# A change to a kernel

A Trainium2 kernel in raw Bass. Each change is traced through the code before it is run; then its result is given, and at the end why.

## The kernel

This version passes the check below. Parts that the changes do not touch are left out, as marked.

~~~python
from contextlib import ExitStack
import concourse.bass as bass
from concourse import mybir
FP32 = mybir.dt.float32
INT32 = mybir.dt.int32
ALU = mybir.AluOpType
ACT = mybir.ActivationFunctionType
AX = mybir.AxisListType
P = 128
TILES = 8
SLOTS = 5
RING = 3
WIN = 72
FAR = 2.0 ** 50
NEG = -1e30
SLOPE = 0.2
EPS = 1e-5
CB = 4
def gnn(nc, x, src, dst, edge_attr, w0, att_src, att_dst, bias0, w_pre, b_pre, w1, b1, w2, b2, out):
    N, D = x.shape
    E = src.shape[0]
    GE = P * TILES
    GROUPS = -(-E // GE)
    ROUNDS = (GROUPS - 1) // SLOTS
    LAST = GROUPS - 1
    LAST_P = (E - LAST * GE) // TILES
    assert LAST == ROUNDS * SLOTS and LAST_P * TILES == E - LAST * GE
    D1 = D + 1
    D2 = D + 2
    CN = CB * P
    CHUNKS = -(-N // CN)
    LAST_N = N - (CHUNKS - 1) * CN
    assert LAST_N <= P and CHUNKS % RING == 1
    FULL = N // P
    NP = CHUNKS * CN
    assert NP >= N + WIN
    TG = GROUPS // 2
    assert GROUPS == 2 * TG and TG <= P
    MAXW = -(-(N - 1) // WIN)
    BITS = N.bit_length()
    ctx = ExitStack()
    with ctx:
        def sb(name, shape, dt=FP32):
            return ctx.enter_context(nc.sbuf_tensor(name, shape, dt))
        def sem(name):
            return ctx.enter_context(nc.semaphore(name))
        def sems(name, n):
            return [sem(f"{name}{i}") for i in range(n)]
        table0 = nc.dram_tensor("table0", (N, D2), FP32, kind="Internal").ap()
        table1 = nc.dram_tensor("table1", (N, D), FP32, kind="Internal").ap()
        iota = sb("iota", [P, NP], mybir.dt.int16)
        adst = sb("adst", [P, NP])
        peak = sb("peak", [P, NP])
        acc = sb("acc", [D1, NP])
        x1 = sb("x1", [P, NP // P, D])
# ... lines 56 to 59 left out
        onehot = sb("onehot", [P, SLOTS, TILES * WIN])
# ... lines 61 to 73 left out
        ident = sb("ident", [P, P])
# ... lines 75 to 88 left out
        xs = sb("xs", [P, RING, CB * D])
        colw = sb("colw", [D1, RING, CN])
        colv = sb("colv", [D1, RING, CN])
        zcol = sb("zcol", [P, RING, CN])
        rowt = sb("rowt", [P, RING, CB * D2])
# ... lines 94 to 103 left out
        low = sb("low", [TG, 2])
# ... lines 105 to 107 left out
        extra = sb("extra", [TG, 2])
        line = sb("line", [1, 2, GROUPS])
        upto = sb("upto", [1, GROUPS])
        run = sb("run", [1, GROUPS])
        win_tab = sb("win_tab", [1, 3, GROUPS], INT32)
        flat = onehot[0:1, :, :].rearrange("p s n -> p (s n)")
        flat_n = (CHUNKS - 1) * GROUPS
        begun = flat[:, 0:flat_n].rearrange("p (c g) -> p c g", g=GROUPS)
        ready = flat[:, flat_n:flat_n + (ROUNDS + 1) * (CHUNKS - 1)].rearrange("p (r c) -> p r c", c=CHUNKS - 1)
        since = sb("since", [1, CHUNKS - 1])
        ready_n = sb("ready_n", [1, ROUNDS + 1])
        due_tab = sb("due_tab", [1, 2, ROUNDS + 1], INT32)
        bank = [ctx.enter_context(nc.psum_tensor(f"bank{i}", [P, 512], FP32)) for i in range(8)]
        s_xa = sem("s_xa")
        s_xb = sem("s_xb")
        s_w0 = sem("s_w0")
        s_w = sem("s_w")
        s_turn = sem("s_turn")
        s_bias = sem("s_bias")
        s_dsts = sem("s_dsts")
        s_const = sem("s_const")
        s_fill = sem("s_fill")
        s_prep = sem("s_prep")
        s_prepc = sem("s_prepc")
        s_line = sem("s_line")
        s_tab0 = sem("s_tab0")
        s_tab = sem("s_tab")
        s_mark = sem("s_mark")
        s_v = sem("s_v")
        a_x = sem("a_x")
        a_t = sem("a_t")
        a_tc = sem("a_tc")
        a_row = sem("a_row")
        a_rowc = sem("a_rowc")
        a_keep = sem("a_keep")
        a_st = sems("a_st", RING)
        a_free = sem("a_free")
        a_col = sem("a_col")
        a_colc = sem("a_colc")
        a_h = sem("a_h")
        a_hc = sem("a_hc")
        a_peak = sem("a_peak")
# ... lines 150 to 177 left out
            def __init__(self, n):
                self.src = sems(f"e{n}_src", SLOTS)
                self.dst = sems(f"e{n}_dst", SLOTS)
                self.attr = sems(f"e{n}_attr", SLOTS)
                self.rows = sems(f"e{n}_rows", SLOTS)
                self.go = sem(f"e{n}_go")
                self.free = sem(f"e{n}_free")
                self.pad = sem(f"e{n}_pad")
                self.acc = sem(f"e{n}_acc")
                self.v = sem(f"e{n}_v")
        class Top:
            def __init__(self, n):
                self.top = sem(f"{n}_top")
                self.topt = sem(f"{n}_topt")
                self.away = sem(f"{n}_away")
                self.diag = sem(f"{n}_diag")
                self.topb = sem(f"{n}_topb")
                self.score = sem(f"{n}_score")
                self.w = sem(f"{n}_w")
# ... lines 197 to 203 left out
        p_topb, px_topb = bank[1][:, 0:WIN], bank[4][:, 0:WIN]
        p_acc0, px_acc0 = bank[2][0:D1, 0:WIN], bank[5][0:D1, 0:WIN]
        p_node, p_node2 = bank[6], bank[7]
        p_acc1, px_acc1 = [bank[i][0:D, 0:WIN] for i in range(SLOTS)], bank[5][0:D, 0:WIN]
        assert SLOTS <= 5
        def by_tile(t):
            return t.rearrange("p (j n) -> p j n", j=TILES)
        def rows0(u):
            return rows[:, u, :].rearrange("p (j d) -> p j d", j=TILES)
        def rows1(u):
            return rows[:, u, 0:TILES * D].rearrange("p (j d) -> p j d", j=TILES)
        def over_tiles(t):
            return t[:, None, :].broadcast_to([P, TILES, WIN])
        def over_window(t):
            return t[:, :, None].broadcast_to([P, TILES, WIN])
        def by_block(t, w=D):
            return t[:, 0:CB * w].rearrange("p (b d) -> p b d", d=w)
        def columns(c):
            return bass.ds(c * CN, CN)
        def groups(eng, body, after_round=None):
            with eng.Fori(0, ROUNDS) as it:
                for u in range(SLOTS):
                    body(it * SLOTS + u, it, u)
                if after_round:
                    after_round(it)
            return body(LAST, ROUNDS, 0)
        chunk_regs = {}
        def due(eng, k, body):
            n = eng.value_load(due_tab[0:1, 0, bass.ds(k, 1)], min_val=0, max_val=CHUNKS - 1)
            with eng.If(n > 0):
                first = eng.value_load(due_tab[0:1, 1, bass.ds(k, 1)], min_val=0, max_val=CHUNKS - 2)
                if eng not in chunk_regs:
                    chunk_regs[eng] = eng.alloc_register("chunk")
                chunk_reg = chunk_regs[eng]
                eng.reg_mov(chunk_reg, first)
                with eng.Fori(0, n):
                    body(eng.snap(chunk_reg, min_val=0, max_val=CHUNKS - 2))
                    eng.reg_add(chunk_reg, chunk_reg, 1)
        def rest(eng, body):
            due(eng, ROUNDS, body)
            body(CHUNKS - 1, 1)
        def nodes(c, blocks):
            return bass.ds(c * CN, blocks * P)
        def chunks(eng, *stages, enter=None):
            most = max(lead for lead, _ in stages)
            rounds = (CHUNKS - most) // RING
            def peeled(t):
                for lead, body in stages:
                    if 0 <= t + lead < CHUNKS:
                        body(t + lead, (t + lead) % RING)
            for t in range(-most, 0):
                peeled(t)
            if enter:
                enter()
            with eng.Fori(0, rounds) as it:
                for u in range(RING):
                    for lead, body in stages:
                        body(it * RING + (u + lead), (u + lead) % RING)
            for t in range(rounds * RING, CHUNKS):
                peeled(t)
        class Steps:
            def __init__(self, eng, s, base, most):
                self.eng, self.s, self.base, self.n, self.most = eng, s, base, 0, most
            def step(self, ins):
                self.n += 1
                assert self.n <= self.most
                ins.then_inc(self.s, 1)
            def wait(self, n=None):
                self.eng.wait_ge(self.s, self.base + (n or self.n))
            def link(self, ins):
                self.step(ins)
                self.wait()
            def done(self):
                assert self.n == self.most
        block = ctx.enter_context(nc.Block())
        @block.sync
        def _(sp):
            part = 2 * CB
            sp.dma_start(w0x[0:D, 0:D], w0).then_inc(s_w0, 16)
            sp.dma_start(att[:, 0:1], att_src.rearrange("(d a) -> d a", a=1)).then_inc(s_w0, 16)
            sp.dma_start(att[:, 1:2], att_dst.rearrange("(d a) -> d a", a=1)).then_inc(s_w0, 16)
            sp.dma_start(x1[:, 0:part, :], x[0:part * P, :].rearrange("(b p) d -> p b d", p=P)).then_inc(s_xa, 16)
            sp.wait_ge(s_fill, 1)
            sp.dma_start(x1[:, part:FULL, :], x[part * P:FULL * P, :].rearrange("(b p) d -> p b d", p=P))\
                .then_inc(s_xb, 16)
            sp.dma_start(x1[0:N - FULL * P, FULL, :], x[FULL * P:N, :]).then_inc(s_xb, 16)
            sp.dma_start(w_prex[0:D, :], w_pre).then_inc(s_w, 16)
            sp.dma_start(w_prex[D:D1, :], b_pre.rearrange("(a d) -> a d", a=1)).then_inc(s_w, 16)
            sp.dma_start(w1s[:, :], w1).then_inc(s_w, 16)
            sp.dma_start(w2s[:, :], w2).then_inc(s_w, 16)
            sp.dma_start(b1s[:, :], b1.rearrange("(d a) -> d a", a=1)).then_inc(s_w, 16)
            sp.dma_start(b2s[:, :], b2.rearrange("(d a) -> d a", a=1)).then_inc(s_w, 16)
            sp.wait_ge(s_turn, 1)
            sp.dma_start(turn_b[D:D1, 0:D], bias0.rearrange("(a d) -> a d", a=1)).then_inc(s_bias, 16)
            def store_table():
                sp.sem_inc(a_free, RING)
                with sp.Fori(0, CHUNKS // RING) as it:
                    for u in range(RING):
                        c = it * RING + u
                        sp.wait_ge(a_rowc, c + 1)
                        sp.dma_start(table0[bass.ds(c * CN, CN), :].rearrange("(b p) d -> p b d", p=P),
                                     by_block(rowt[:, u, :], D2)).then_inc(a_st[u], 16)
                        sp.wait_ge(a_st[u], 16 * (it + 1))
                        sp.sem_inc(a_free, 1)
                sp.wait_ge(a_rowc, CHUNKS)
                sp.dma_start(table0[(CHUNKS - 1) * CN:N, :], rowt[0:LAST_N, 0, 0:D2]).then_inc(a_st[0], 16)
                sp.wait_ge(a_st[0], 16 * (CHUNKS // RING + 1))
            def load_edges(e, attrs):
                def body(g, it, u):
                    n = LAST_P * TILES if g is LAST else GE
                    m = n // TILES
                    sp.wait_ge(e.free, g + 1)
                    sp.dma_start(src_i[0:m, u, :], src[bass.ds(g * GE, n)].rearrange("(p j) -> p j", j=TILES))\
                        .then_inc(e.src[u], 16)
                    if g is LAST:
                        sp.dma_start(dst_i[:, u, :], no_node[:, :]).then_inc(e.pad, 16)
                        sp.wait_ge(e.pad, 16)
                    sp.dma_start(dst_i[0:m, u, :], dst[bass.ds(g * GE, n)].rearrange("(p j) -> p j", j=TILES))\
                        .then_inc(e.dst[u], 16)
                    if attrs:
                        sp.dma_start(attr[0:m, u, :],
                                     edge_attr[bass.ds(g * GE, n), :].rearrange("(p j) d -> p (j d)", j=TILES))\
                            .then_inc(e.attr[u], 16)
                return body
            store_table()
            groups(sp, load_edges(e0, False))
            sp.wait_ge(e0.free, GROUPS + SLOTS)
            groups(sp, load_edges(e1, True))
        @block.gpsimd
        def _(pool):
            pool.memset(ident[:, :], 0.0).then_inc(s_const, 1)
            pool.wait_ge(s_const, 1)
            pool.affine_select(out=ident[:, :], in_=ident[:, :], compare_op=ALU.not_equal, fill=1.0,
                               base=0, pattern=[[-1, P]], channel_multiplier=1).then_inc(s_const, 1)
            pool.iota(steps_i[:, :], pattern=[[WIN, MAXW]], base=WIN, channel_multiplier=0).then_inc(s_const, 1)
            pool.iota(iota[:, :], pattern=[[1, NP]], base=0, channel_multiplier=0).then_inc(s_const, 1)
            def gather(e, table, width):
                def body(g, it, u):
                    pool.wait_ge(e.src[u], 16 * (it + 1))
                    pool.sem_inc(e.go, 1)
                    for j in range(TILES):
                        pool.indirect_dma_start(rows[:, u, j * width:(j + 1) * width], None, table,
                                                bass.IndirectOffsetOnAxis(ap=src_i[:, u, j:j + 1], axis=0))\
                            .then_inc(e.rows[u], 16)
                return body
            pool.wait_ge(a_st[0], 16 * (CHUNKS // RING + 1))
            for u in range(1, RING):
                pool.wait_ge(a_st[u], 16 * (CHUNKS // RING))
            groups(pool, gather(e0, table0, D2))
            pool.wait_ge(m_st, 16 * CHUNKS)
            groups(pool, gather(e1, table1, D))
        @block.scalar
        def _(act):
            act.dma_start(dsts[:, 0, :], dst[0:TG * GE].rearrange("(p e) -> p e", e=GE)).then_inc(s_dsts, 16)
            act.dma_start(dsts[0:TG - 1, 1, :], dst[TG * GE:LAST * GE].rearrange("(p e) -> p e", e=GE))\
                .then_inc(s_dsts, 16)
# ... lines 360 to 364 left out
            act.dma_start(dsts[TG - 1:TG, 1, tail:GE].rearrange("p (a b) -> p a b", b=rep),
                          dst[E - rep:E].rearrange("(p a b) -> p a b", p=1, a=1)
                          .broadcast_to([1, (GE - tail) // rep, rep])).then_inc(s_dsts, 16)
            def turned(c, u):
                act.wait_ge(a_t, c + 1)
                act.activation(colw[0:D, u, :], bank[u][0:D, :], ACT.Copy).then_inc(a_tc, 1)
            def columns0(c, u):
                act.wait_ge(a_h, c + 1)
                act.activation(acc[0:D, columns(c)], bank[6][0:D, :], ACT.Copy).then_inc(a_hc, 1)
                act.wait_ge(a_col, c + 1)
                act.activation(adst[:, columns(c)], bank[u][:, :], ACT.Copy)
                act.activation(zcol[:, u, :], bank[3 + u][:, :], ACT.Copy, scale=SLOPE).then_inc(a_colc, 1)
            act.wait_ge(s_fill, 2)
            act.sem_inc(a_hc, 1)
            chunks(act, (0, turned))
            chunks(act, (0, columns0))
            def away(g, it, u):
                first = act.value_load(win_tab[0:1, 0, bass.ds(g, 1)], min_val=0, max_val=(MAXW + 1) << BITS)
                act.reg_alu(act_lo, first, (1 << BITS) - 1, ALU.bitwise_and)
                lo = act.snap(act_lo, min_val=0, max_val=N - 1)
                act.wait_ge(e0.dst[u], 16 * (it + 1))
                act.activation(far_dst[:, u, :], dst_i[:, u, :], ACT.Copy, scale=-FAR).then_inc(e0_far, 1)
                act.wait_ge(e0_far, g + 1)
                for j in range(TILES):
                    last = act.activation(by_tile(onehot[:, u, :])[:, j, :], iota[:, bass.ds(lo, WIN)], ACT.Square,
                                          scale=FAR, bias=far_dst[:, u, j:j + 1])
                last.then_inc(t0.away, 1)
# ... lines 392 to 423 left out
            def store(dram, c, blocks):
                if blocks == CB:
                    return act.dma_start(dram[bass.ds(c * CN, CN), :].rearrange("(b p) d -> p b d", p=P),
                                         by_block(rowt[:, 0, :]))
                return act.dma_start(dram[c * CN:N, :], rowt[0:LAST_N, 0, 0:D])
# ... lines 429 to 432 left out
            def final(c, blocks=CB):
                act.wait_ge(f_y1, c + 1)
                act.activation(colw[0:D, 0, 0:blocks * P], p_node[0:D, 0:blocks * P], ACT.Gelu, bias=b1s[:, 0:1])\
                    .then_inc(f_g1, 1)
                act.wait_ge(f_y2, c + 1)
                act.activation(colv[0:D, 0, 0:blocks * P], p_node2[0:D, 0:blocks * P], ACT.Gelu, bias=b2s[:, 0:1])\
                    .then_inc(f_g2, 1)
                act.wait_ge(f_var, c + 1)
                act.activation(var[:, 1, 0:blocks], var[:, 0, 0:blocks], ACT.Sqrt).then_inc(f_dev, 1)
                act.wait_ge(f_o, c + 1)
                store(out, c, blocks).then_inc(f_st, 16)
                act.wait_ge(f_st, 16 * (c + 1))
# ... lines 445 to 447 left out
        @block.tensor
        def _(pe):
            pe.wait_ge(s_w0, 16 * 3)
            pe.wait_ge(s_const, 4)
            pe.wait_ge(s_fill, 2)
            pe.transpose(bank[7][0:D, 0:D], w0x[0:D, 0:D], ident[0:D, 0:D]).then_inc(s_prep, 1)
            pe.wait_ge(s_prepc, 1)
            pe.matmul(bank[7][0:D, 128:130], w0t[:, :], att[:, :], start=True, stop=True).then_inc(s_prep, 1)
            pe.wait_ge(s_prepc, 2)
            def turn(c, u):
                pe.wait_ge(a_x, c + 1)
                for b in range(CB):
                    last = pe.transpose(bank[u][0:D, b * P:(b + 1) * P], xs[:, u, b * D:(b + 1) * D], ident[:, :])
                last.then_inc(a_t, 1)
            def project(c, u):
                pe.wait_ge(a_tc, c + 1)
                for b in range(CB):
                    last = pe.matmul(bank[3 + u][:, b * D2:(b + 1) * D2], colw[:, u, b * P:(b + 1) * P], w0x[:, :],
                                     start=True, stop=True)
                last.then_inc(a_row, 1)
            chunks(pe, (1, turn), (0, project))
            pe.wait_ge(s_tab0, 1)
            for k in range(2):
                pe.matmul(bank[7][0:1, k * TG:(k + 1) * TG], low[:, k:k + 1], ident[0:TG, 0:TG], start=True, stop=True)
                last = pe.matmul(bank[7][0:1, GROUPS + k * TG:GROUPS + (k + 1) * TG], extra[:, k:k + 1],
                                 ident[0:TG, 0:TG], start=True, stop=True)
            last.then_inc(s_line, 1)
            def by_column(c, u):
                xt = peak[0:D, columns(c)]
                pe.wait_ge(a_peak, c + 1)
                pe.wait_ge(a_hc, c + 1)
                pe.matmul(bank[6][0:D, :], w0x[0:D, 0:D], xt, start=True, stop=True).then_inc(a_h, 1)
                pe.matmul(bank[u][:, :], w0dst[:, :], xt, start=True, stop=True)
                pe.matmul(bank[3 + u][:, :], w0both[:, :], xt, start=True, stop=True).then_inc(a_col, 1)
            pe.wait_ge(a_rowc, CHUNKS)
            pe.wait_ge(a_keep, CHUNKS)
            chunks(pe, (0, by_column))
            pe.wait_ge(a_peak, CHUNKS + RING)
            pe.matmul(p_acc0, zeros[:, 0:D1], zeros[:, 0:WIN], start=True, stop=True).then_inc(e0.acc, 1)
            pe.wait_ge(s_tab, 2)
            def spread_top(t, top_t, topb, n):
                pe.wait_ge(t.top, n)
                pe.transpose(top_t, top[:, :], ident[:, :]).then_inc(t.topt, 1)
                pe.wait_ge(t.diag, n)
                pe.matmul(topb, ones[0:WIN, :], top_diag[:, :], start=True, stop=True).then_inc(t.topb, 1)
            def window_sum(total, weights, u, tiles):
                for j in tiles:
                    last = pe.matmul(total, rows0(u)[:, j, 0:D1], by_tile(weights)[:, j, :],
                                     start=j == 0, stop=j == TILES - 1)
                return last
# ... lines 498 to 534 left out
            def window1(total, hot, u, counted):
                for j in range(TILES):
                    last = pe.matmul(total, rows1(u)[:, j, :], by_tile(hot)[:, j, :],
                                     start=j == 0, stop=j == TILES - 1)
                last.then_inc(counted, 1)
            def gather_sum(g, it, u):
                pe.wait_ge(e1_hot, g + 1)
                pe.wait_ge(e1_msg, g + 1)
                window1(p_acc1[u], onehot[:, u, :], u, e1.acc)
                further = pe.value_load(win_tab[0:1, 1, bass.ds(g, 1)], min_val=0, max_val=MAXW)
                with pe.If(further > 0):
                    before = pe.value_load(win_tab[0:1, 2, bass.ds(g, 1)], min_val=0, max_val=GROUPS * MAXW)
                    with pe.Fori(0, further) as k:
                        pe.wait_ge(x1_hot, before + k + 1)
                        window1(px_acc1, onehot_x[:, :], u, x1_acc)
            def final(c, blocks=CB):
                pe.wait_ge(f_go, c + 1)
                pe.matmul(p_node[0:D, 0:blocks * P], w1s[:, :], acc[0:D, nodes(c, blocks)], start=True, stop=True)\
                    .then_inc(f_y1, 1)
                pe.wait_ge(f_g1, c + 1)
                pe.matmul(p_node2[0:D, 0:blocks * P], w2s[:, :], colw[0:D, 0, 0:blocks * P], start=True, stop=True)\
                    .then_inc(f_y2, 1)
                pe.wait_ge(f_s, c + 1)
                for b in range(blocks):
                    last = pe.transpose(p_node[:, b * D:(b + 1) * D], colv[0:D, 0, b * P:(b + 1) * P],
                                        ident[0:D, 0:D])
                last.then_inc(f_t, 1)
            groups(pe, gather_sum, lambda it: due(pe, it, final))
            rest(pe, final)
        @block.vector
        def _(v):
            v.sem_inc(e0.free, SLOTS - 1)
            v.sem_inc(e1.free, SLOTS - 1)
            v.memset(x1[:, N // P:NP // P, :], 0.0).then_inc(s_fill, 1)
            v.memset(ones[:, :], 1.0)
            v.memset(run[:, :], 1.0)
            v.memset(zeros[:, :], 0.0)
            v.memset(no_node[:, :], -1)
            v.memset(fade[:, :, :], 1.0)
            v.memset(colw[D:D1, :, :], 1.0)
            v.memset(acc[D:D1, :], 1.0)
            v.memset(w0x[D:D1, :], 0.0).then_inc(s_v, 1)
            v.wait_ge(s_v, 1)
            v.memset(w0x[D:D1, D:D1], 1.0)
            v.memset(w0x[0:D, D:D1], 0.0).then_inc(s_fill, 1)
            v.wait_ge(s_const, 2)
            v.tensor_copy(turn_b[:, :], ident[0:D1, 0:D1]).then_inc(s_turn, 1)
            v.wait_ge(s_prep, 1)
            v.tensor_copy(w0t[:, :], bank[7][0:D, 0:D]).then_inc(s_prepc, 1)
            v.wait_ge(s_prep, 2)
            v.tensor_copy(w0x[0:D, D1:D2], bank[7][0:D, 128:129])
            v.tensor_copy(w0att[:, :], bank[7][0:D, 128:130]).then_inc(s_v, 1)
            v.wait_ge(s_v, 2)
            v.tensor_scalar(w0dst[:, :], ones[0:D, :], w0att[:, 1:2], None, ALU.mult)
            v.tensor_scalar(w0both[:, :], ones[0:D, :], w0att[:, 0:1], w0att[:, 1:2], ALU.mult, ALU.add)\
                .then_inc(s_prepc, 1)
            v.wait_ge(s_xa, 16)
            def stage(c, u):
                v.tensor_copy(by_block(xs[:, u, :]), x1[:, bass.ds(c * CB, CB), :]).then_inc(a_x, 1)
            def keep_turned(c, u):
                v.wait_ge(a_tc, c + 1)
                v.tensor_copy(peak[0:D, columns(c)], colw[0:D, u, :]).then_inc(a_keep, 1)
            def copy_out(c, u):
                v.wait_ge(a_row, c + 1)
                v.wait_ge(a_free, c + 1)
                v.tensor_copy(rowt[:, u, :], bank[3 + u][:, 0:CB * D2]).then_inc(a_rowc, 1)
            chunks(v, (2, stage), (1, keep_turned), (0, copy_out), enter=lambda: v.wait_ge(s_xb, 32))
            v.sem_inc(a_peak, RING)
            v.wait_ge(s_dsts, 64)
            v.wait_ge(s_const, 4)
            v.tensor_reduce(low[:, :], dsts[:, :, :], AX.X, ALU.min)
            v.tensor_reduce(high[:, :], dsts[:, :, :], AX.X, ALU.max).then_inc(s_v, 1)
            v.wait_ge(s_v, 3)
            v.tensor_tensor(high[:, :], high[:, :], low[:, :], ALU.subtract).then_inc(s_v, 1)
            v.wait_ge(s_v, 4)
            v.tensor_tensor(more[:, :, :], high[:, :, None].broadcast_to([TG, 2, MAXW]),
                            steps_i[:, None, :].broadcast_to([TG, 2, MAXW]), ALU.is_ge).then_inc(s_v, 1)
            v.wait_ge(s_v, 5)
            v.tensor_reduce(extra[:, :], more[:, :, :], AX.X, ALU.add).then_inc(s_tab0, 1)
            v.wait_ge(s_line, 1)
            v.tensor_copy(line[:, :, :].rearrange("p a g -> p (a g)"), bank[7][0:1, 0:2 * GROUPS]).then_inc(s_v, 1)
            v.wait_ge(s_v, 6)
            v.tensor_copy(win_tab[:, 1, :], line[:, 1, :])
            v.scalar_tensor_tensor(win_tab[:, 0, :], line[:, 1, :], float(1 << BITS), line[:, 0, :], ALU.mult, ALU.add)
            v.tensor_tensor_scan(upto[:, :], run[:, :], line[:, 1, :], 0.0, ALU.mult, ALU.add).then_inc(s_v, 1)
            v.wait_ge(s_v, 7)
            v.tensor_tensor(win_tab[:, 2, :], upto[:, :], line[:, 1, :], ALU.subtract).then_inc(s_tab, 1)
            v.tensor_tensor(begun, line[:, 0, None, :].broadcast_to([1, CHUNKS - 1, GROUPS]),
                            iota[0:1, CN:CHUNKS * CN:CN][:, :, None].broadcast_to([1, CHUNKS - 1, GROUPS]),
                            ALU.is_lt).then_inc(s_v, 1)
            v.wait_ge(s_v, 8)
            v.tensor_tensor(begun, begun, iota[0:1, 1:GROUPS + 1][:, None, :].broadcast_to([1, CHUNKS - 1, GROUPS]),
                            ALU.mult).then_inc(s_v, 1)
            v.wait_ge(s_v, 9)
            v.tensor_reduce(since[:, :], begun, AX.X, ALU.max).then_inc(s_v, 1)
            v.wait_ge(s_v, 10)
            v.tensor_tensor(ready[:, :, :], since[:, None, :].broadcast_to([1, ROUNDS + 1, CHUNKS - 1]),
                            iota[0:1, SLOTS - 1:GROUPS + SLOTS - 1:SLOTS][:, :, None]
                            .broadcast_to([1, ROUNDS + 1, CHUNKS - 1]), ALU.is_le).then_inc(s_v, 1)
            v.wait_ge(s_v, 11)
            v.tensor_reduce(ready_n[:, :], ready[:, :, :], AX.X, ALU.add).then_inc(s_v, 1)
            v.memset(due_tab[:, 1, 0:1], 0)
            v.wait_ge(s_v, 12)
            v.tensor_copy(due_tab[:, 0, 0:1], ready_n[:, 0:1])
            v.tensor_tensor(due_tab[:, 0, 1:ROUNDS + 1], ready_n[:, 1:ROUNDS + 1], ready_n[:, 0:ROUNDS],
                            ALU.subtract)
            v.tensor_copy(due_tab[:, 1, 1:ROUNDS + 1], ready_n[:, 0:ROUNDS]).then_inc(s_tab, 1)
            v.wait_ge(s_tab, 2)
            def peaks(c, u):
                v.wait_ge(a_colc, c + 1)
                v.tensor_tensor(peak[:, columns(c)], bank[3 + u][:, :], zcol[:, u, :], ALU.max).then_inc(a_peak, 1)
            chunks(v, (0, peaks))
            v.wait_ge(a_peak, CHUNKS + RING)
            prev_reg = v.alloc_register("prev_window")
            now_reg = v.alloc_register("window")
            at_reg = v.alloc_register("at_window")
            def load_window(g):
                return v.value_load(win_tab[0:1, 0, bass.ds(g, 1)], min_val=0, max_val=(MAXW + 1) << BITS)
            windows = {}
            def set_window(before, now, u):
                if u == 0:
                    v.reg_mov(prev_reg, before)
                    v.reg_mov(now_reg, now)
                else:
                    windows["before"], windows["now"] = before, now
            def window(u, name):
                if u == 0:
                    windows["before"] = v.snap(prev_reg, min_val=0, max_val=N - 1)
                    windows["now"] = v.snap(now_reg, min_val=0, max_val=(MAXW + 1) << BITS)
                now = windows["now"]
                lo_reg, further_reg = v.alloc_register(f"lo_{name}"), v.alloc_register(f"further_{name}")
                v.reg_alu(lo_reg, now, (1 << BITS) - 1, ALU.bitwise_and)
                v.reg_alu(further_reg, now, BITS, ALU.logical_shift_right)
                lo = v.snap(lo_reg, True, min_val=0, max_val=N - 1)
                further = v.snap(further_reg, True, min_val=0, max_val=MAXW)
                return lo, further, windows["before"]
            def scores(st, lo, u):
                st.link(v.tensor_tensor(by_tile(other[:, :]), over_window(dst_i[:, u, :]),
                                        over_tiles(iota[:, bass.ds(lo, WIN)]), ALU.not_equal))
                st.link(v.scalar_tensor_tensor(by_tile(other[:, :]), by_tile(other[:, :]), NEG,
                                               over_window(rows0(u)[:, :, D1]), ALU.mult, ALU.add))
            def largest(t):
                v.tensor_reduce(top[:, :], other[:, :].rearrange("p (j n) -> p n j", j=TILES), AX.X, ALU.max)\
                    .then_inc(t.top, 1)
            def shift(st, lo):
                st.step(v.tensor_tensor(by_tile(score[:, :]), by_tile(other[:, :]),
                                        over_tiles(adst[:, bass.ds(lo, WIN)]), ALU.add))
# ... lines 682 to 700 left out
            STEPSX = 11
# ... lines 702 to 759 left out
            def middle(c, blocks=CB):
# ... lines 761 to 771 left out
                v.sem_inc(s_mark, 1)
                v.tensor_copy(acc[0:D, nodes(c, blocks)], colw[0:D, 0, 0:blocks * P]).then_inc(m_kc, 1)
                v.wait_ge(m_kc, c + 1)
                st.done()
            def middle_due(it):
                v.wait_ge(e0.free, it * SLOTS + 2 * SLOTS - 1)
                due(v, it, middle)
            set_window(0, load_window(0), 0)
            prev = groups(v, attend, middle_due)
            v.wait_ge(e0.acc, GROUPS + 1)
            v.tensor_tensor(acc[:, bass.ds(prev, WIN)], acc[:, bass.ds(prev, WIN)], fade[:, 0, :], ALU.mult).then_inc(s_v, 1)
            v.wait_ge(s_v, 13)
            v.tensor_tensor(acc[:, bass.ds(prev, WIN)], acc[:, bass.ds(prev, WIN)], p_acc0, ALU.add).then_inc(e0.free, 1)
            v.wait_ge(e0.free, GROUPS + SLOTS)
            rest(v, middle)
            v.wait_ge(m_kc, CHUNKS)
            def message(g, it, u):
                lo, further, prev = window(u, f"1_{u}_{g is LAST}")
                v.wait_ge(e1.dst[u], 16 * (it + 1))
                v.tensor_tensor(by_tile(onehot[:, u, :]), over_window(dst_i[:, u, :]),
                                over_tiles(iota[:, bass.ds(lo, WIN)]), ALU.is_equal).then_inc(e1_hot, 1)
                v.wait_ge(e1.rows[u], 16 * TILES * (it + 1))
                v.wait_ge(e1.attr[u], 16 * (it + 1))
# ... lines 795 to 830 left out
            def final_due(it):
                v.wait_ge(e1.free, it * SLOTS + 2 * SLOTS - 1)
                due(v, it, final)
# ... lines 834 to 841 left out
_INS = ['x', 'src', 'dst', 'edge_attr_96', 'L0_gnn_W', 'L0_gnn_att_src', 'L0_gnn_att_dst', 'L0_gnn_bias',
        'L1_gnn_W_pre', 'L1_gnn_b_pre', 'L1_gnn_W1', 'L1_gnn_b1', 'L1_gnn_W2', 'L1_gnn_b2']
def kernel(**inputs):
# ... lines 845 to 850 left out
    for name in _INS:
        a = _np.ascontiguousarray(inputs[name])
        arrays[f"in_{name}_dram"] = a
        args.append(nc.dram_tensor(f"in_{name}_dram", a.shape, _mybir.dt.from_np(a.dtype), kind="ExternalInput").ap())
    shape = inputs['x'].shape
    args.append(nc.dram_tensor("out_0_dram", shape, _mybir.dt.float32, kind="ExternalOutput").ap())
# ... lines 857 to 860 left out
~~~

## The check

Each version is built for the chip and then run in the instruction-level simulator with its race detector on. The run must end, and the outputs must be finite and agree with the reference within bounds. A version can fail by a data race, a semaphore race, a deadlock, NaN or inf, wrong values, a read of memory that it has not written, or a refusal by the build. The simulator fills memory that was never written with NaN and refuses most reads of bytes that still belong to an earlier tile. The race detector takes semaphore waits and drains, with what follows from them, as order. Queue order serves between TensorE's matmuls and transposes, except in the row-tile case below; on another engine it does not order a compute instruction's write after an earlier compute instruction's read, whatever the distance. It also counts as data races, when nothing orders them, two engines on one PSUM bank and 32-partition quadrant, reads included; two matmuls from different row tiles of one tiling mode into one bank and quadrant; and two Pool instructions in which different Q7 cores both read or both write the same 16 partitions, the cores being counted from each operand's start partition. A wait on an engine's compute instruction covers its earlier compute instructions. Most reads of SBUF or PSUM bytes last written under another tensor's name are refused, padding included.

## Change 1, to the kernel above

~~~diff
--- before.py
+++ after.py
@@ -110,16 +110,18 @@
         upto = sb("upto", [1, GROUPS])
         run = sb("run", [1, GROUPS])
         win_tab = sb("win_tab", [1, 3, GROUPS], INT32)
-        flat = onehot[0:1, :, :].rearrange("p s n -> p (s n)")
-        flat_n = (CHUNKS - 1) * GROUPS
-        begun = flat[:, 0:flat_n].rearrange("p (c g) -> p c g", g=GROUPS)
-        ready = flat[:, flat_n:flat_n + (ROUNDS + 1) * (CHUNKS - 1)].rearrange("p (r c) -> p r c", c=CHUNKS - 1)
+        group_no = sb("group_no", [TG, 2], INT32)
+        chunk_end = sb("chunk_end", [TG, CHUNKS - 1], INT32)
+        begun = sb("begun", [TG, CHUNKS - 1, 2])
+        begun_col = sb("begun_col", [2 * (CHUNKS - 1), 1])
         since = sb("since", [1, CHUNKS - 1])
+        ready = onehot[0:1, :, :].rearrange("p s n -> p (s n)")[:, 0:(ROUNDS + 1) * (CHUNKS - 1)]\
+            .rearrange("p (r c) -> p r c", c=CHUNKS - 1)
         ready_n = sb("ready_n", [1, ROUNDS + 1])
         due_tab = sb("due_tab", [1, 2, ROUNDS + 1], INT32)
         bank = [ctx.enter_context(nc.psum_tensor(f"bank{i}", [P, 512], FP32)) for i in range(8)]
-        s_xa = sem("s_xa")
-        s_xb = sem("s_xb")
+        parts = [(0, 2), (2, 4), (4, 8), (8, CHUNKS - 1)]
+        s_x = sems("s_x", len(parts) + 1)
         s_w0 = sem("s_w0")
         s_w = sem("s_w")
         s_turn = sem("s_turn")
@@ -130,10 +132,13 @@
         s_prep = sem("s_prep")
         s_prepc = sem("s_prepc")
         s_line = sem("s_line")
+        s_begun = sem("s_begun")
+        s_since = sem("s_since")
         s_tab0 = sem("s_tab0")
         s_tab = sem("s_tab")
         s_mark = sem("s_mark")
         s_v = sem("s_v")
+        a_in = sem("a_in")
         a_x = sem("a_x")
         a_t = sem("a_t")
         a_tc = sem("a_tc")
@@ -141,7 +146,6 @@
         a_rowc = sem("a_rowc")
         a_keep = sem("a_keep")
         a_st = sems("a_st", RING)
-        a_free = sem("a_free")
         a_col = sem("a_col")
         a_colc = sem("a_colc")
         a_h = sem("a_h")
@@ -204,6 +208,9 @@
         p_topb, px_topb = bank[1][:, 0:WIN], bank[4][:, 0:WIN]
         p_acc0, px_acc0 = bank[2][0:D1, 0:WIN], bank[5][0:D1, 0:WIN]
         p_node, p_node2 = bank[6], bank[7]
+        p_line = bank[7][0:1, 0:2 * GROUPS]
+        p_begun = bank[7][0:2 * (CHUNKS - 1), 2 * GROUPS:2 * GROUPS + TG]
+        p_since = bank[7][0:1, 0:2 * (CHUNKS - 1)]
         p_acc1, px_acc1 = [bank[i][0:D, 0:WIN] for i in range(SLOTS)], bank[5][0:D, 0:WIN]
         assert SLOTS <= 5
         def by_tile(t):
@@ -244,21 +251,20 @@
             body(CHUNKS - 1, 1)
         def nodes(c, blocks):
             return bass.ds(c * CN, blocks * P)
-        def chunks(eng, *stages, enter=None):
+        def chunks(eng, *stages):
             most = max(lead for lead, _ in stages)
             rounds = (CHUNKS - most) // RING
             def peeled(t):
                 for lead, body in stages:
-                    if 0 <= t + lead < CHUNKS:
-                        body(t + lead, (t + lead) % RING)
+                    c = t + lead
+                    if 0 <= c < CHUNKS:
+                        body(c, c % RING, c // RING)
             for t in range(-most, 0):
                 peeled(t)
-            if enter:
-                enter()
             with eng.Fori(0, rounds) as it:
                 for u in range(RING):
                     for lead, body in stages:
-                        body(it * RING + (u + lead), (u + lead) % RING)
+                        body(it * RING + (u + lead), (u + lead) % RING, it + (u + lead) // RING)
             for t in range(rounds * RING, CHUNKS):
                 peeled(t)
         class Steps:
@@ -278,36 +284,38 @@
         block = ctx.enter_context(nc.Block())
         @block.sync
         def _(sp):
-            part = 2 * CB
             sp.dma_start(w0x[0:D, 0:D], w0).then_inc(s_w0, 16)
             sp.dma_start(att[:, 0:1], att_src.rearrange("(d a) -> d a", a=1)).then_inc(s_w0, 16)
             sp.dma_start(att[:, 1:2], att_dst.rearrange("(d a) -> d a", a=1)).then_inc(s_w0, 16)
-            sp.dma_start(x1[:, 0:part, :], x[0:part * P, :].rearrange("(b p) d -> p b d", p=P)).then_inc(s_xa, 16)
+            for i, (a, b) in enumerate(parts):
+                sp.dma_start(x1[:, a * CB:b * CB, :], x[a * CN:b * CN, :].rearrange("(b p) d -> p b d", p=P))\
+                    .then_inc(s_x[i], 16)
             sp.wait_ge(s_fill, 1)
-            sp.dma_start(x1[:, part:FULL, :], x[part * P:FULL * P, :].rearrange("(b p) d -> p b d", p=P))\
-                .then_inc(s_xb, 16)
-            sp.dma_start(x1[0:N - FULL * P, FULL, :], x[FULL * P:N, :]).then_inc(s_xb, 16)
+            sp.dma_start(x1[0:LAST_N, (CHUNKS - 1) * CB, :], x[(CHUNKS - 1) * CN:N, :]).then_inc(s_x[-1], 16)
             sp.dma_start(w_prex[0:D, :], w_pre).then_inc(s_w, 16)
             sp.dma_start(w_prex[D:D1, :], b_pre.rearrange("(a d) -> a d", a=1)).then_inc(s_w, 16)
             sp.dma_start(w1s[:, :], w1).then_inc(s_w, 16)
             sp.dma_start(w2s[:, :], w2).then_inc(s_w, 16)
             sp.dma_start(b1s[:, :], b1.rearrange("(d a) -> d a", a=1)).then_inc(s_w, 16)
             sp.dma_start(b2s[:, :], b2.rearrange("(d a) -> d a", a=1)).then_inc(s_w, 16)
+            for i, (a, b) in enumerate(parts):
+                sp.wait_ge(s_x[i], 16)
+                sp.sem_inc(a_in, b - a)
+            sp.wait_ge(s_x[-1], 16)
+            sp.sem_inc(a_in, 1)
             sp.wait_ge(s_turn, 1)
             sp.dma_start(turn_b[D:D1, 0:D], bias0.rearrange("(a d) -> a d", a=1)).then_inc(s_bias, 16)
             def store_table():
-                sp.sem_inc(a_free, RING)
+                for u in range(RING):
+                    sp.sem_inc(a_st[u], 16)
                 with sp.Fori(0, CHUNKS // RING) as it:
                     for u in range(RING):
                         c = it * RING + u
                         sp.wait_ge(a_rowc, c + 1)
                         sp.dma_start(table0[bass.ds(c * CN, CN), :].rearrange("(b p) d -> p b d", p=P),
                                      by_block(rowt[:, u, :], D2)).then_inc(a_st[u], 16)
-                        sp.wait_ge(a_st[u], 16 * (it + 1))
-                        sp.sem_inc(a_free, 1)
                 sp.wait_ge(a_rowc, CHUNKS)
                 sp.dma_start(table0[(CHUNKS - 1) * CN:N, :], rowt[0:LAST_N, 0, 0:D2]).then_inc(a_st[0], 16)
-                sp.wait_ge(a_st[0], 16 * (CHUNKS // RING + 1))
             def load_edges(e, attrs):
                 def body(g, it, u):
                     n = LAST_P * TILES if g is LAST else GE
@@ -335,8 +343,12 @@
             pool.wait_ge(s_const, 1)
             pool.affine_select(out=ident[:, :], in_=ident[:, :], compare_op=ALU.not_equal, fill=1.0,
                                base=0, pattern=[[-1, P]], channel_multiplier=1).then_inc(s_const, 1)
+            pool.iota(group_no[:, :], pattern=[[TG, 2]], base=1, channel_multiplier=1)
+            pool.iota(chunk_end[:, :], pattern=[[CN, CHUNKS - 1]], base=CN, channel_multiplier=0)
             pool.iota(steps_i[:, :], pattern=[[WIN, MAXW]], base=WIN, channel_multiplier=0).then_inc(s_const, 1)
             pool.iota(iota[:, :], pattern=[[1, NP]], base=0, channel_multiplier=0).then_inc(s_const, 1)
+            pool.wait_ge(s_const, 4)
+            pool.memset(acc[D:D1, :], 1.0).then_inc(s_const, 1)
             def gather(e, table, width):
                 def body(g, it, u):
                     pool.wait_ge(e.src[u], 16 * (it + 1))
@@ -346,9 +358,8 @@
                                                 bass.IndirectOffsetOnAxis(ap=src_i[:, u, j:j + 1], axis=0))\
                             .then_inc(e.rows[u], 16)
                 return body
-            pool.wait_ge(a_st[0], 16 * (CHUNKS // RING + 1))
-            for u in range(1, RING):
-                pool.wait_ge(a_st[u], 16 * (CHUNKS // RING))
+            for u in range(RING):
+                pool.wait_ge(a_st[u], 16 * (1 + CHUNKS // RING + (u == 0)))
             groups(pool, gather(e0, table0, D2))
             pool.wait_ge(m_st, 16 * CHUNKS)
             groups(pool, gather(e1, table1, D))
@@ -365,10 +376,10 @@
             act.dma_start(dsts[TG - 1:TG, 1, tail:GE].rearrange("p (a b) -> p a b", b=rep),
                           dst[E - rep:E].rearrange("(p a b) -> p a b", p=1, a=1)
                           .broadcast_to([1, (GE - tail) // rep, rep])).then_inc(s_dsts, 16)
-            def turned(c, u):
+            def turned(c, u, r):
                 act.wait_ge(a_t, c + 1)
                 act.activation(colw[0:D, u, :], bank[u][0:D, :], ACT.Copy).then_inc(a_tc, 1)
-            def columns0(c, u):
+            def columns0(c, u, r):
                 act.wait_ge(a_h, c + 1)
                 act.activation(acc[0:D, columns(c)], bank[6][0:D, :], ACT.Copy).then_inc(a_hc, 1)
                 act.wait_ge(a_col, c + 1)
@@ -448,31 +459,35 @@
         @block.tensor
         def _(pe):
             pe.wait_ge(s_w0, 16 * 3)
-            pe.wait_ge(s_const, 4)
+            pe.wait_ge(s_const, 2)
             pe.wait_ge(s_fill, 2)
             pe.transpose(bank[7][0:D, 0:D], w0x[0:D, 0:D], ident[0:D, 0:D]).then_inc(s_prep, 1)
             pe.wait_ge(s_prepc, 1)
             pe.matmul(bank[7][0:D, 128:130], w0t[:, :], att[:, :], start=True, stop=True).then_inc(s_prep, 1)
             pe.wait_ge(s_prepc, 2)
-            def turn(c, u):
+            def turn(c, u, r):
                 pe.wait_ge(a_x, c + 1)
                 for b in range(CB):
                     last = pe.transpose(bank[u][0:D, b * P:(b + 1) * P], xs[:, u, b * D:(b + 1) * D], ident[:, :])
                 last.then_inc(a_t, 1)
-            def project(c, u):
+            def project(c, u, r):
                 pe.wait_ge(a_tc, c + 1)
                 for b in range(CB):
                     last = pe.matmul(bank[3 + u][:, b * D2:(b + 1) * D2], colw[:, u, b * P:(b + 1) * P], w0x[:, :],
                                      start=True, stop=True)
                 last.then_inc(a_row, 1)
-            chunks(pe, (1, turn), (0, project))
             pe.wait_ge(s_tab0, 1)
             for k in range(2):
-                pe.matmul(bank[7][0:1, k * TG:(k + 1) * TG], low[:, k:k + 1], ident[0:TG, 0:TG], start=True, stop=True)
-                last = pe.matmul(bank[7][0:1, GROUPS + k * TG:GROUPS + (k + 1) * TG], extra[:, k:k + 1],
-                                 ident[0:TG, 0:TG], start=True, stop=True)
-            last.then_inc(s_line, 1)
-            def by_column(c, u):
+                pe.matmul(p_line[:, k * TG:(k + 1) * TG], low[:, k:k + 1], ident[0:TG, 0:TG], start=True, stop=True)
+                pe.matmul(p_line[:, GROUPS + k * TG:GROUPS + (k + 1) * TG], extra[:, k:k + 1],
+                          ident[0:TG, 0:TG], start=True, stop=True)
+            pe.transpose(p_begun, begun[:, :, :].rearrange("p c k -> p (c k)"), ident[0:TG, 0:TG])\
+                .then_inc(s_line, 1)
+            chunks(pe, (1, turn), (0, project))
+            pe.wait_ge(s_begun, 1)
+            pe.matmul(p_since, begun_col[:, :], ident[0:2 * (CHUNKS - 1), 0:2 * (CHUNKS - 1)], start=True, stop=True)\
+                .then_inc(s_since, 1)
+            def by_column(c, u, r):
                 xt = peak[0:D, columns(c)]
                 pe.wait_ge(a_peak, c + 1)
                 pe.wait_ge(a_hc, c + 1)
@@ -572,7 +587,6 @@
             v.memset(no_node[:, :], -1)
             v.memset(fade[:, :, :], 1.0)
             v.memset(colw[D:D1, :, :], 1.0)
-            v.memset(acc[D:D1, :], 1.0)
             v.memset(w0x[D:D1, :], 0.0).then_inc(s_v, 1)
             v.wait_ge(s_v, 1)
             v.memset(w0x[D:D1, D:D1], 1.0)
@@ -588,20 +602,8 @@
             v.tensor_scalar(w0dst[:, :], ones[0:D, :], w0att[:, 1:2], None, ALU.mult)
             v.tensor_scalar(w0both[:, :], ones[0:D, :], w0att[:, 0:1], w0att[:, 1:2], ALU.mult, ALU.add)\
                 .then_inc(s_prepc, 1)
-            v.wait_ge(s_xa, 16)
-            def stage(c, u):
-                v.tensor_copy(by_block(xs[:, u, :]), x1[:, bass.ds(c * CB, CB), :]).then_inc(a_x, 1)
-            def keep_turned(c, u):
-                v.wait_ge(a_tc, c + 1)
-                v.tensor_copy(peak[0:D, columns(c)], colw[0:D, u, :]).then_inc(a_keep, 1)
-            def copy_out(c, u):
-                v.wait_ge(a_row, c + 1)
-                v.wait_ge(a_free, c + 1)
-                v.tensor_copy(rowt[:, u, :], bank[3 + u][:, 0:CB * D2]).then_inc(a_rowc, 1)
-            chunks(v, (2, stage), (1, keep_turned), (0, copy_out), enter=lambda: v.wait_ge(s_xb, 32))
-            v.sem_inc(a_peak, RING)
             v.wait_ge(s_dsts, 64)
-            v.wait_ge(s_const, 4)
+            v.wait_ge(s_const, 3)
             v.tensor_reduce(low[:, :], dsts[:, :, :], AX.X, ALU.min)
             v.tensor_reduce(high[:, :], dsts[:, :, :], AX.X, ALU.max).then_inc(s_v, 1)
             v.wait_ge(s_v, 3)
@@ -609,38 +611,50 @@
             v.wait_ge(s_v, 4)
             v.tensor_tensor(more[:, :, :], high[:, :, None].broadcast_to([TG, 2, MAXW]),
                             steps_i[:, None, :].broadcast_to([TG, 2, MAXW]), ALU.is_ge).then_inc(s_v, 1)
-            v.wait_ge(s_v, 5)
+            v.tensor_tensor(begun[:, :, :], low[:, None, :].broadcast_to([TG, CHUNKS - 1, 2]),
+                            chunk_end[:, :, None].broadcast_to([TG, CHUNKS - 1, 2]), ALU.is_lt).then_inc(s_v, 1)
+            v.wait_ge(s_v, 6)
+            v.tensor_tensor(begun[:, :, :], begun[:, :, :], group_no[:, None, :].broadcast_to([TG, CHUNKS - 1, 2]),
+                            ALU.mult)
             v.tensor_reduce(extra[:, :], more[:, :, :], AX.X, ALU.add).then_inc(s_tab0, 1)
+            def stage(c, u, r):
+                v.wait_ge(a_in, c + 1)
+                v.tensor_copy(by_block(xs[:, u, :]), x1[:, bass.ds(c * CB, CB), :]).then_inc(a_x, 1)
+            def keep_turned(c, u, r):
+                v.wait_ge(a_tc, c + 1)
+                v.tensor_copy(peak[0:D, columns(c)], colw[0:D, u, :]).then_inc(a_keep, 1)
+            def copy_out(c, u, r):
+                v.wait_ge(a_row, c + 1)
+                v.wait_ge(a_st[u], 16 * (r + 1))
+                v.tensor_copy(rowt[:, u, :], bank[3 + u][:, 0:CB * D2]).then_inc(a_rowc, 1)
+            chunks(v, (2, stage), (1, keep_turned), (0, copy_out))
+            v.sem_inc(a_peak, RING)
             v.wait_ge(s_line, 1)
-            v.tensor_copy(line[:, :, :].rearrange("p a g -> p (a g)"), bank[7][0:1, 0:2 * GROUPS]).then_inc(s_v, 1)
-            v.wait_ge(s_v, 6)
+            v.tensor_reduce(begun_col[:, :], p_begun, AX.X, ALU.max)
+            v.tensor_copy(line[:, :, :].rearrange("p a g -> p (a g)"), p_line).then_inc(s_begun, 1)
+            v.wait_ge(s_begun, 1)
             v.tensor_copy(win_tab[:, 1, :], line[:, 1, :])
             v.scalar_tensor_tensor(win_tab[:, 0, :], line[:, 1, :], float(1 << BITS), line[:, 0, :], ALU.mult, ALU.add)
             v.tensor_tensor_scan(upto[:, :], run[:, :], line[:, 1, :], 0.0, ALU.mult, ALU.add).then_inc(s_v, 1)
             v.wait_ge(s_v, 7)
             v.tensor_tensor(win_tab[:, 2, :], upto[:, :], line[:, 1, :], ALU.subtract).then_inc(s_tab, 1)
-            v.tensor_tensor(begun, line[:, 0, None, :].broadcast_to([1, CHUNKS - 1, GROUPS]),
-                            iota[0:1, CN:CHUNKS * CN:CN][:, :, None].broadcast_to([1, CHUNKS - 1, GROUPS]),
-                            ALU.is_lt).then_inc(s_v, 1)
+            v.wait_ge(s_since, 1)
+            v.wait_ge(s_const, 5)
+            v.tensor_reduce(since[:, :], p_since.rearrange("p (c k) -> p c k", k=2), AX.X, ALU.max).then_inc(s_v, 1)
             v.wait_ge(s_v, 8)
-            v.tensor_tensor(begun, begun, iota[0:1, 1:GROUPS + 1][:, None, :].broadcast_to([1, CHUNKS - 1, GROUPS]),
-                            ALU.mult).then_inc(s_v, 1)
-            v.wait_ge(s_v, 9)
-            v.tensor_reduce(since[:, :], begun, AX.X, ALU.max).then_inc(s_v, 1)
-            v.wait_ge(s_v, 10)
             v.tensor_tensor(ready[:, :, :], since[:, None, :].broadcast_to([1, ROUNDS + 1, CHUNKS - 1]),
                             iota[0:1, SLOTS - 1:GROUPS + SLOTS - 1:SLOTS][:, :, None]
                             .broadcast_to([1, ROUNDS + 1, CHUNKS - 1]), ALU.is_le).then_inc(s_v, 1)
-            v.wait_ge(s_v, 11)
+            v.wait_ge(s_v, 9)
             v.tensor_reduce(ready_n[:, :], ready[:, :, :], AX.X, ALU.add).then_inc(s_v, 1)
             v.memset(due_tab[:, 1, 0:1], 0)
-            v.wait_ge(s_v, 12)
+            v.wait_ge(s_v, 10)
             v.tensor_copy(due_tab[:, 0, 0:1], ready_n[:, 0:1])
             v.tensor_tensor(due_tab[:, 0, 1:ROUNDS + 1], ready_n[:, 1:ROUNDS + 1], ready_n[:, 0:ROUNDS],
                             ALU.subtract)
             v.tensor_copy(due_tab[:, 1, 1:ROUNDS + 1], ready_n[:, 0:ROUNDS]).then_inc(s_tab, 1)
             v.wait_ge(s_tab, 2)
-            def peaks(c, u):
+            def peaks(c, u, r):
                 v.wait_ge(a_colc, c + 1)
                 v.tensor_tensor(peak[:, columns(c)], bank[3 + u][:, :], zcol[:, u, :], ALU.max).then_inc(a_peak, 1)
             chunks(v, (0, peaks))
@@ -780,7 +794,7 @@
             prev = groups(v, attend, middle_due)
             v.wait_ge(e0.acc, GROUPS + 1)
             v.tensor_tensor(acc[:, bass.ds(prev, WIN)], acc[:, bass.ds(prev, WIN)], fade[:, 0, :], ALU.mult).then_inc(s_v, 1)
-            v.wait_ge(s_v, 13)
+            v.wait_ge(s_v, 11)
             v.tensor_tensor(acc[:, bass.ds(prev, WIN)], acc[:, bass.ds(prev, WIN)], p_acc0, ALU.add).then_inc(e0.free, 1)
             v.wait_ge(e0.free, GROUPS + SLOTS)
             rest(v, middle)
~~~

### Trace

1. The hunks, in order.
   - Buffers: `group_no`, `chunk_end`, `begun`, `begun_col` become tensors of their own; `ready` moves to the front of `onehot`. `parts`, `s_x`, `s_begun`, `s_since`, `a_in` arrive; `s_xa`, `s_xb`, `a_free` go.
   - PSUM views `p_line`, `p_begun`, `p_since`, all in bank 7.
   - `chunks` loses `enter` and passes a trip number `r` to each body.
   - SP: x is loaded in four parts plus a tail, then `a_in` is raised; `store_table` pre-credits `a_st[u]` by 16 and no longer waits for `a_st`.
   - Pool: two more iotas, `acc[D:D1, :]` memset, new `a_st` thresholds.
   - ACT: signatures only.
   - PE: `s_const` wait 4 becomes 2; the table matmuls and a transpose move before the chunk loop; `p_since` matmul after it.
   - Vector: the acc memset goes, low/high/begun move ahead of the chunk loop, `s_v` is renumbered.

2. x loading. Parts cover chunks 0-1, 2-3, 4-7, 8 to CHUNKS-2; the tail covers `LAST_N` rows of block `(CHUNKS - 1) * CB`. Does the zero memset of `x1[:, N // P:NP // P, :]` collide? CHUNKS is N / CN rounded up, so N // P is at least (CHUNKS-1)*CB and the four parts end before it. The tail follows `sp.wait_ge(s_fill, 1)`. Every byte of the last chunk is therefore written by memset or DMA.

3. `a_in`. SP raises it 2, 2, 4, CHUNKS-9, 1, each after the matching `s_x[i]` wait: 2, 4, 8, CHUNKS-1, CHUNKS. `stage` waits `c + 1`: chunk 0 needs 1 and finds 2; chunk 2 needs 3 and finds 4 after part 1; chunk CHUNKS-1 needs the tail. All increments come from one sequencer in program order, and each `s_x` semaphore carries one DMA. This also orders Vector's own zero memset with its later read.

4. `r`. In the loop, chunk it*3+u+lead has slot (u+lead)%3 and `r` = it+(u+lead)//3, its quotient by 3. With CHUNKS = 3m+1 and lead 2, rounds is m-1; the peeled end gives `copy_out(3m, 0, m)`. The peeled forms use c // RING, which agrees.

5. `a_st`. SP adds 16 to each, then stores with +16. Can `v.wait_ge(a_st[u], 16 * (r + 1))` be met early? At r=0 it needs 16, the credit alone; slot u's first store is issued only after `a_rowc` says that copy is done. At r=1 it needs 32: credit plus the complete first store. The second store on u waits for `a_rowc` of that second copy, hence for 32. So one DMA at most is in flight per semaphore, and partial increments cannot fill a threshold. At the end a_st[0] reaches 16*(m+2), the others 16*(m+1), exactly Pool's `16 * (1 + CHUNKS // RING + (u == 0))`.

6. Is mixing an engine credit with DMA increments allowed? The Trainium skill's DMA page advises a dedicated semaphore that is 0 at the first DMA use, and waits on multiples of 16. Here the value is 16 at first use. Arithmetic and order hold: the credit precedes the store on SP, and the store also follows Vector's wait on the credit. Whether the builder rejects the mixture is not shown; this stays a residual risk rather than a traced fault.

7. The dropped final SP wait. Who now protects `rowt` and `table0`? Pool waits for all stores before any gather; Vector needs gathered rows (`rows0(u)[:, :, D1]` in `attend`) before it gets to `middle`, so a later `rowt` write follows. The matching `e0.rows` wait is in left-out lines. Edge loads starting earlier write `src_i` and `dst_i`, under `e.free`.

8. Pool. Counts: memset 1, select 2, steps_i 3, iota 4, acc memset 5. The acc memset starts at partition D, so its core is counted differently from the start-0 instructions that write the same partitions. `pool.wait_ge(s_const, 4)` stands before it, which closes the overlap. The new iotas start at partition 0 like their neighbours. Vector's `s_const` wait of 3 covers `group_no` and `chunk_end`, earlier on Pool. PE's wait of 2 covers `ident`, all it needs.

9. `acc[D:D1, :]`, formerly set by Vector. ACT writes only rows 0:D. Vector takes `v.wait_ge(s_const, 5)` before `s_tab` reaches 2, and PE waits `s_tab` 2 before the edge phase; row D is ordered before its users there.

10. Values. `group_no[p, k]` = 1 + p + k*TG, which is g+1 in the line layout. `chunk_end[c]` = CN*(c+1). `begun` = (low < end)*(g+1), as before. The transpose of [TG, 2(CHUNKS-1)] gives row 2c+k; the maximum over p yields `begun_col`; `begun_col` as stationary times identity gives one row; the maximum over k gives `since`. Small integers in fp32 remain exact.

11. Vector ordering. s_v: 3 high, 4 difference, 5 more, 6 begun, 7 upto, 8 since, 9 ready, 10 ready_n, 11 fade. Each wait matches. The in-place multiply follows wait 6. It has no increment, but the next reduce raises `s_tab0` and a wait on that covers earlier Vector work, so PE reads the finished product. `s_begun` on the line copy likewise covers `begun_col`.

12. Bank 7. PE's first table matmul follows `s_prepc` 2, after Vector's last prep read. Chunk work uses banks 0-5, so line and begun survive until Vector reads after `s_line`. `p_since` overwrites line columns only after `s_begun` 1; Vector reads it after `s_since`. No pair touches bank 7 unordered. All operands start at partition 0, so no second row tile arises. The repeated starts clear bits, not data, per the Trainium skill's PSUM page. Widths fit one bank if 2*GROUPS+TG <= 512; the printed lines do not give GROUPS. The old layout bound, (CHUNKS-1)*(GROUPS+ROUNDS+1) <= 2880, with at least nine chunk ends as `parts` implies, makes GROUPS at most about 266, so it does not prove the fit by itself.

13. Deadlock. Vector raises `s_turn` and `s_tab0` before staging; SP needs `s_turn` before the credits, PE needs `s_tab0` before turning. PE's `s_begun` wait and Vector's `s_line` wait come after both finish the chunk loops; `s_since` depends only on `s_begun`. `a_peak` credit precedes the latter. No cycle appears.

14. Space grows by well under 2 KiB, and net five semaphores. The riskiest new access is `copy_out` rewriting `rowt`, closed by `v.wait_ge(a_st[u], 16 * (r + 1))`. The remaining doubts are the mixed semaphore and unseen sizes. A pass is forecast.

Verdict before the run: it passes the check (chance of passing: 80 in 100).

### Result

The version passed the check.

## Why change 1 passed

A near version failed with a semaphore race:

~~~text
SemaphoreRace: DVE (I-2739) waits for semaphore $100 s_x0 >= 16, which can be met by SP (I-55) (incremented it to 16) and also by SP (I-68) (incremented it to 80): on hardware the wait may pass after either.
~~~

From that version to this one:

~~~diff
--- before.py
+++ after.py
@@ -121,5 +121,6 @@
         due_tab = sb("due_tab", [1, 2, ROUNDS + 1], INT32)
         bank = [ctx.enter_context(nc.psum_tensor(f"bank{i}", [P, 512], FP32)) for i in range(8)]
-        s_x = sems("s_x", RING)
+        parts = [(0, 2), (2, 4), (4, 8), (8, CHUNKS - 1)]
+        s_x = sems("s_x", len(parts) + 1)
         s_w0 = sem("s_w0")
         s_w = sem("s_w")
@@ -138,4 +139,5 @@
         s_mark = sem("s_mark")
         s_v = sem("s_v")
+        a_in = sem("a_in")
         a_x = sem("a_x")
         a_t = sem("a_t")
@@ -286,10 +288,9 @@
             sp.dma_start(att[:, 0:1], att_src.rearrange("(d a) -> d a", a=1)).then_inc(s_w0, 16)
             sp.dma_start(att[:, 1:2], att_dst.rearrange("(d a) -> d a", a=1)).then_inc(s_w0, 16)
-            for c in range(CHUNKS - 1):
-                sp.dma_start(x1[:, c * CB:(c + 1) * CB, :],
-                             x[c * CN:(c + 1) * CN, :].rearrange("(b p) d -> p b d", p=P)).then_inc(s_x[c % RING], 16)
+            for i, (a, b) in enumerate(parts):
+                sp.dma_start(x1[:, a * CB:b * CB, :], x[a * CN:b * CN, :].rearrange("(b p) d -> p b d", p=P))\
+                    .then_inc(s_x[i], 16)
             sp.wait_ge(s_fill, 1)
-            sp.dma_start(x1[0:LAST_N, (CHUNKS - 1) * CB, :], x[(CHUNKS - 1) * CN:N, :])\
-                .then_inc(s_x[(CHUNKS - 1) % RING], 16)
+            sp.dma_start(x1[0:LAST_N, (CHUNKS - 1) * CB, :], x[(CHUNKS - 1) * CN:N, :]).then_inc(s_x[-1], 16)
             sp.dma_start(w_prex[0:D, :], w_pre).then_inc(s_w, 16)
             sp.dma_start(w_prex[D:D1, :], b_pre.rearrange("(a d) -> a d", a=1)).then_inc(s_w, 16)
@@ -298,4 +299,9 @@
             sp.dma_start(b1s[:, :], b1.rearrange("(d a) -> d a", a=1)).then_inc(s_w, 16)
             sp.dma_start(b2s[:, :], b2.rearrange("(d a) -> d a", a=1)).then_inc(s_w, 16)
+            for i, (a, b) in enumerate(parts):
+                sp.wait_ge(s_x[i], 16)
+                sp.sem_inc(a_in, b - a)
+            sp.wait_ge(s_x[-1], 16)
+            sp.sem_inc(a_in, 1)
             sp.wait_ge(s_turn, 1)
             sp.dma_start(turn_b[D:D1, 0:D], bias0.rearrange("(a d) -> a d", a=1)).then_inc(s_bias, 16)
@@ -613,5 +619,5 @@
             v.tensor_reduce(extra[:, :], more[:, :, :], AX.X, ALU.add).then_inc(s_tab0, 1)
             def stage(c, u, r):
-                v.wait_ge(s_x[u], 16 * (r + 1))
+                v.wait_ge(a_in, c + 1)
                 v.tensor_copy(by_block(xs[:, u, :]), x1[:, bass.ds(c * CB, CB), :]).then_inc(a_x, 1)
             def keep_turned(c, u, r):
~~~

The easiest place to break was the arrival of x. Several loads are in flight at once, and the Trainium skill's DMA page says a semaphore shared by two of them can reach a threshold before the earlier load has fully landed; it asks for one semaphore per in-flight slot.

The near version issued `.then_inc(s_x[c % RING], 16)` for every chunk but the last and raised `s_x[(CHUNKS - 1) % RING]` for the tail, with no wait for an earlier load in between, while `stage` waited `s_x[u]` for `16 * (r + 1)`. The message shows the result: `s_x0 >= 16` can be met by I-55, which took it to 16, and by I-68, which took it to 80. Five loads thus shared `s_x0`; I-55 is likely chunk 0 and I-68 likely the tail.

The passing version gives each part and the tail its own semaphore, `.then_inc(s_x[i], 16)` and `s_x[-1]`. SP waits for 16 on each, then raises `a_in` by 2, 2, 4, CHUNKS-9 and 1. `v.wait_ge(a_in, c + 1)` therefore counts increments from one sequencer in a fixed order.

The table stores still reuse `a_st[u]`, but a later store follows `a_rowc`, and that copy follows `v.wait_ge(a_st[u], 16 * (r + 1))`, so one store at most is outstanding per slot.

The trace in hindsight. The forecast was right. Step 3 decided it: one DMA per `s_x` semaphore and ordered `a_in` sums; step 5 closes the same hazard on `a_st`. The pass settles step 6 for the build and checker only. The DMA page's "must be 0 at first DMA use" against a credit of 16 was not run on a chip.

Step 12's open width closes by arithmetic if I-68 is the tail: 80/16 = 5 loads on `s_x0` gives CHUNKS 13, so 12*(GROUPS+ROUNDS+1) <= 2880 caps GROUPS, which is 5*ROUNDS + 1, at 196, and 2.5*196 = 490 stays under 512. Step 7 rested partly on left-out lines.

To carry over. When several DMA loads are issued without waits between them, check that each increment a consumer's wait does not count is ordered after that wait or after the increments it counts; a running count is sound where one sequencer raises it after waiting for each load's own full 16.
